# A change to a kernel

A Trainium2 kernel in raw Bass. Each change is traced through the code before it is run; then its result is given, and at the end why.

## The inputs

From the reference program:

~~~python
kernel_name = 'mk_adj_preln_d4_adj_r2_7baa1c'
~~~

The reference program's inputs, by name, type and shape:

~~~text
x: float32 [128, 64, 384]
adj: float32 [128, 64, 64]
L0_gnn_W_left: float32 [2, 384, 384]
L0_gnn_W_right: float32 [2, 384, 384]
L0_gnn_W_lin: float32 [2, 384, 384]
L0_gnn_b_lin: float32 [2, 384]
L0_gnn_ln_a: float32 [2, 384]
L0_gnn_ln_b: float32 [2, 384]
L1_gnn_Wq: float32 [384, 384]
L1_gnn_bq: float32 [384]
L1_gnn_Wk: float32 [384, 384]
L1_gnn_bk: float32 [384]
L1_gnn_Wv: float32 [384, 384]
L1_gnn_bv: float32 [384]
L1_gnn_beta: float32 []
L2_gnn_Wl: float32 [2, 384, 384]
L2_gnn_bl: float32 [2, 384]
L2_gnn_Ws: float32 [2, 384, 384]
L2_gnn_bs: float32 [2, 384]
L2_gnn_Wr: float32 [2, 384, 384]
L2_gnn_br: float32 [2, 384]
L2_gnn_ln_w: float32 [2, 384]
L2_gnn_ln_b: float32 [2, 384]
L3_gnn_Wq: float32 [384, 384]
L3_gnn_Wk: float32 [384, 384]
L3_gnn_Wv: float32 [384, 384]
L3_gnn_bv: float32 [384]
L3_gnn_Wo: float32 [384, 384]
L3_gnn_bo: float32 [384]
~~~

## The kernel

This version passes the check below. Parts that the changes do not touch are left out, as marked.

~~~python
from contextlib import ExitStack
import numpy as np
import concourse.bass as bass
from concourse import mybir
F32 = mybir.dt.float32
F32R = mybir.dt.float32r
ALU = mybir.AluOpType
ACT = mybir.ActivationFunctionType
AX = mybir.AxisListType
P = 128
S = 64
H = 384
C = H // P
B = 128
T = 4
GT = T * P
NG = B * S // GT
HEADS = 12
HD = H // HEADS
HC = P // HD
LOOP = NG // 2 - 1
# ... lines 22 to 32 left out
PHASES = [
    dict(kind="gnn", mats=(0, 1, 2), wT=2, wN=1, rows=(V_L0B0,), cols=(), norm=None, first=True, second=False),
    dict(kind="gnn", mats=(3, 4, 5), wT=2, wN=1, rows=(V_L0B1, V_L0A1, V_L0N1), cols=(V_L0A0, V_L0N0), norm=True,
         first=False, second=True),
    dict(kind="att1", mats=(6, 7, 8), wT=2, wN=1, rows=(V_BV,), cols=(V_BQ, V_BK), norm=None, first=False,
         second=False),
    dict(kind="gcn", mats=(9, 10, 11), wT=0, wN=3, rows=(V_BL0, V_BS0, V_BR0), cols=(), norm=None, first=True,
         second=False),
    dict(kind="gcn", mats=(12, 13, 14), wT=0, wN=3, rows=(V_BL1, V_BS1, V_BR1, V_G1, V_N1), cols=(V_G0, V_N0),
         norm=True, first=False, second=True),
# ... lines 43 to 48 stand in the diff
    def __add__(self, d):
        return Group(self.turn, self.p + d)
    @property
    def par(self):
        return self.p % 2
    @property
    def index(self):
        return self.turn * 2 + self.p
# ... lines 57 to 59 left out
class Steps:
    def __init__(self, sem):
        self.sem, self.per, self.base = sem, 4, LEAD
    def at(self, g, k):
        return g.turn * (2 * self.per) + (g.p * self.per + k + 1 + self.base)
    def next_phase(self):
        self.base += NG * self.per
class Loads:
    def __init__(self, sems):
        self.sems, self.base, self.used = sems, 1, True
    def sem(self, g):
        return self.sems[g.par]
    def at(self, g):
        return g.turn * 16 + 16 * (g.p // 2 + 1 + self.base)
    def next_phase(self):
        self.base += NG // 2 if self.used else 0
def graph_layers(nc, x_in, adj, w_all, v_all, v_cols, beta, masks, x_mid, z_mid, out):
    x_view = [t.rearrange("(g t p) f -> g p t f", p=P, t=T) for t in (x_in, x_mid, z_mid, out)]
    adj_view = adj.rearrange("(g t a) q k -> g a q t k", t=T, a=2)
    adjc_view = adj.rearrange("(g t a) q k -> g (a q) t k", t=T, a=2)
    w_view = w_all.rearrange("m (c p) o -> m p c o", p=P)
    with ExitStack() as ctx:
        def sb(name, shape, dt=F32):
            return ctx.enter_context(nc.sbuf_tensor(name, shape, dt))
        def sem(name):
            return ctx.enter_context(nc.semaphore(name))
        mask = sb("mask", [P, 5, P])
        w_raw = sb("w_raw", [P, C, H])
# ... lines 88 to 94 stand in the diff
        z_sb = sb("z_sb", [P, T, H])
        h_hi = sb("h_hi", [P, C, GT], F32R)
        h_lo = sb("h_lo", [P, C, GT], F32R)
        adjx = sb("adjx", [P, 2, T, P])
        adjc = sb("adjc", [P, 2, T, S])
        biasc = sb("biasc", [P, 2, T, S])
        biasm = sb("biasm", [P, T, S])
        stats = sb("stats", [P, T, 6])
        mv = sb("mv", [P, T, 2])
# ... lines 104 to 115 stand in the diff
        def take(*shape):
            n = int(np.prod(shape))
            view = room[:, at[0]:at[0] + n]
            at[0] += n
# ... lines 120 to 139 left out
        at[0] = 0
        h_full = take(2, C, GT)
        m_T = take(2, C, T, 2, P)
        lin = take(2, T, H)
        at[0] = 2 * C * GT
        lin3 = take(2, 3, T, H)
# ... lines 146 to 151 left out
        d_T = take(2, 2, P)
        junk = take(P)
        c_sb = take(2, H)
# ... lines 155 to 158 left out
        names = ("bn ag ve rstd nb z relu hi lo pp evac_t kxd kxa evac_n s stt mxr absr sub ex sm ri n0 n1 tp pt av o "
                 "olo y xr xb bm bm2 aup alt t1 t2 t3 um nm dd dg dT dT2 cx cc bs ba rp rr vv sq dn rc nbb z1 m1 m2").split()
        st = {n: Steps(sem(f"{n}_done")) for n in names}
# ... lines 162 to 168 stand in the diff
            return ins.then_inc(st[name].sem, 1)
        def after(eng, name, g, k):
# ... lines 171 to 176 stand in the diff
            kind = ph["kind"]
            used = "relu hi lo pp evac_n s ex tp " + {
                "gnn": "evac_t aup alt t1 t2 t3 dd dT cx bs ba rp sq dn rc nbb z1 ",
                "gcn": "um nm dd dg dT dT2 cx cc bs ba rp rr vv sq nbb z1 ",
# ... lines 181 to 213 left out
        def enter(eng, n):
            if n:
                for par in (0, 1):
                    eng.wait_ge(ld["stored"].sems[par], 16 * ld["stored"].base)
# ... lines 218 to 223 left out
        def evac_of_part(eng, ph, g, j):
# ... lines 225 to 228 left out
            elif kind == "gnn" or j < C:
                after(eng, "evac_t", g, j)
            elif j < 2 * C - 1:
                after(eng, "kxd", g, j - C)
# ... lines 233 to 239 stand in the diff
        @block.sync
        def _(sp):
# ... lines 242 to 316 stand in the diff
        def _(pool):
            for s in st.values():
                pool.sem_inc(s.sem, LEAD)
            for s in ld.values():
# ... lines 321 to 327 left out
            for n, ph in phases():
# ... lines 329 to 331 left out
                def norm_root(g):
                    after(pool, "ve", g, 0)
                    after(pool, "z", g, -1)
                    done(nc.gpsimd.tensor_tensor(rstd[:], ve[:], halfs[:, 1], ALU.pow), "rstd")
                if kind.startswith("att"):
                    nc.gpsimd.memset(k_x[:, 1], 0.0).then_inc(room_clear, 1)
                    def shift(g, t):
                        b = t % 2
# ... lines 340 to 347 stand in the diff
                    def norm_low(g, t):
# ... lines 349 to 358 stand in the diff
                    if not ph["norm"]:
# ... lines 360 to 376 stand in the diff
                            if t == 0:
                                pool.wait_ge(ld["adj_in"].sem(g), ld["adj_in"].at(g))
                                pool.wait_ge(ld["adj_in2"].sem(g), ld["adj_in2"].at(g))
                            after(pool, "t1", g, t - 2)
                            done(nc.gpsimd.tensor_tensor(up[:, t % 2], adjx[:, g.par, t], mask[:, K_UP], ALU.mult),
                                 "aup")
# ... lines 383 to 392 left out
                    def affine(g, t):
                        b = t % 2
                        if ph["second"]:
# ... lines 396 to 398 left out
                            done(nc.gpsimd.tensor_tensor(y_sb[:, b], y_sb[:, b], rows[:, ph["wN"] + 1], ALU.add),
                                 "m2")
                    pool.wait_ge(par_in, par_total(n))
                    if not ph["norm"]:
# ... lines 403 to 418 stand in the diff
            pe.wait_ge(boot, 1)
            pe.wait_ge(mask_in, 32)
            ident = mask[:, K_ID]
            for n, ph in phases():
# ... lines 423 to 425 left out
                def turn_h(g, first=False):
                    if ph["norm"]:
                        pe.wait_ge(ld["z_in"].sem(g), ld["z_in"].at(g))
# ... lines 429 to 463 left out
                if kind.startswith("att"):
# ... lines 465 to 477 left out
                    def turn_p(g, t):
                        after(pe, "n0", g, t)
                        after(pe, "n1", g, t)
                        for c in range(C):
                            after(pe, "pt", g, C * t + c - 2)
                            for j in range(HC):
                                mm = nc.tensor.transpose(tp[(C * t + c) % 2][:, j * P:(j + 1) * P],
                                                         px[:, c * HC + j], ident)
                            done(mm, "tp")
# ... lines 487 to 499 left out
                    def finish(g, t):
                        b = t % 2
                        after(pe, "xr", g, t - 1)
                        if kind == "att1":
                            after(pe, "o", g, t)
                            for c in range(C):
                                mm = nc.tensor.transpose(yb[:, c * P:(c + 1) * P], o_T[:, b, c * P:(c + 1) * P], ident)
                        else:
                            after(pe, "olo", g, t)
                            k = 0
                            for c in range(C):
                                for wpart, opart in ((w_hi, o_hi), (w_hi, o_lo), (w_lo, o_hi)):
                                    mm = nc.tensor.matmul(yb[:, 0:H], opart[:, b, c * P:(c + 1) * P],
                                                          wpart[:, 3, c, :], start=(k == 0), stop=(k == 3 * C - 1))
                                    k += 1
                        done(mm, "y")
                    def body(g, one, two):
                        def part(*js):
# ... lines 518 to 549 stand in the diff
                        b = t % 2
                        sc = scores[:, b * 512:(b + 1) * 512]
                        if kind == "gnn":
                            if t == 0:
                                after(pe, "evac_t", g, nT - 1)
                                pe.wait_ge(ld["adj_in"].sem(g), ld["adj_in"].at(g))
                                pe.wait_ge(ld["adj_in2"].sem(g), ld["adj_in2"].at(g))
                            after(pe, "t2", g, t - 2)
                            nc.tensor.transpose(sc[:, 2 * P:3 * P], adjx[:, g.par, t], ident)
                            for c in range(C):
                                mm = nc.tensor.matmul(sc[:, 0:2 * P], h_full[:, g.par, c, t * P:(t + 1) * P],
                                                      m_T[:, g.par, c, t].rearrange("p a k -> p (a k)"),
                                                      start=(c == 0), stop=(c == C - 1))
                        else:
                            after(pe, "relu", g, C - 1)
                            after(pe, "um", g, t - 2)
                            for c in range(C):
                                hh = h_full[:, g.par, c, t * P:(t + 1) * P]
                                mm = nc.tensor.matmul(sc[:, 0:P], hh, hh, start=(c == 0), stop=(c == C - 1))
                        done(mm, "s")
                    def turn_d(g, t):
                        b = t % 2
                        after(pe, "dd", g, t)
                        after(pe, "dT" if kind == "gnn" else "dT2", g, t - 2)
                        done(nc.tensor.transpose(tp[b][:, 0:P], d_sb[:, b], ident), "tp")
                    def mix(g, t):
                        b = t % 2
                        if kind == "gnn":
# ... lines 578 to 592 stand in the diff
                        def part(*js):
# ... lines 594 to 619 stand in the diff
                    pe.wait_ge(room_clear, {"att1": 3, "att3": 6}[kind])
# ... lines 621 to 626 stand in the diff
            act.wait_ge(boot, 1)
            for n, ph in phases():
# ... lines 629 to 636 stand in the diff
                    if t == 0:
                        after(act, "nb", g, 0)
                        after(act, "pp", g + -1, C - 1)
                    settle(act)
                    done(nc.scalar.activation(z_sb[:, t], x_ring[:, bass.ds(g.slot, 1), t].rearrange(
                        "p a f -> p (a f)"), ACT.Identity, bias=negb[:, t:t + 1], scale=rstd[:, t:t + 1]), "z")
# ... lines 643 to 656 left out
                if att:
# ... lines 658 to 678 left out
                    def exps(g, t):
                        after(act, "sub", g, t)
                        done(nc.scalar.activation(s_sb[:, t % 2], s_sb[:, t % 2], ACT.Exp), "ex")
                    def keep_p(g, t):
                        for c in range(C):
                            after(act, "tp", g, C * t + c)
                            if c == 0:
                                after(act, "av", g, t - 1)
                            done(nc.scalar.activation(p_T[:, c], tp[(C * t + c) % 2], ACT.Identity), "pt")
# ... lines 688 to 697 left out
                    def parts_of(g):
                        act.wait_ge(room_clear, {"att1": 3, "att3": 6}[kind])
                        for c in range(C):
# ... lines 701 to 734 stand in the diff
                        src = pp[(g.p * st["pp"].per + C + j) % 2]
                        side, c = divmod(j, C)
                        done(nc.scalar.activation(m_T[:, g.par, c, :, side], src.rearrange("p (t k) -> p t k", k=P),
                                                  ACT.Identity), "evac_t")
                    def exps(g, t):
# ... lines 740 to 750 left out
                    def keep_d(g, t):
                        if kind == "gnn":
                            b = t % 2
                            after(act, "tp", g, t)
                            after(act, "cx", g, t - 2)
                            done(nc.scalar.activation(d_T[:, b, 0], tp[b][:, 0:P], ACT.Identity), "dT")
# ... lines 757 to 763 stand in the diff
                        else:
                            after(act, "xr", g, t - 2)
                            dst = y_sb[:, b]
                        done(nc.scalar.activation(dst, src, ACT.Identity, bias=nscl[:, b:b + 1],
                                                  scale=scl[:, b:b + 1]), "z1")
                    def parts_of(g):
                        for j in range(ph["wT"] * C):
# ... lines 771 to 807 stand in the diff
                    activate(Group(0, 0), c)
                for t in range(T):
                    normed(Group(0, 1), t)
# ... lines 811 to 826 stand in the diff
                    dve.wait_ge(room_clear, {"att1": 3, "att3": 6}[kind])
                def stats_of(g):
                    if ph["norm"]:
                        return
                    dve.wait_ge(ld["x_in"].sem(g), ld["x_in"].at(g))
# ... lines 832 to 844 left out
                def shift_of(g):
                    if ph["norm"]:
                        return
                    after(dve, "rstd", g, 0)
                    after(dve, "z", g, -1)
                    done(nc.vector.scalar_tensor_tensor(out=negb[:], in0=mv[:, :, 0], scalar=-1.0, in1=rstd[:],
                                                        op0=ALU.mult, op1=ALU.mult), "nb")
                def split(g, c):
                    src = h_tmp[:, c] if att else h_full[:, g.par, c]
# ... lines 854 to 859 left out
                def keep_nat(g, i):
                    m, t = divmod(i, T)
                    k = C + ph["wT"] * C + i
                    after(dve, "pp", g, k)
# ... lines 864 to 876 stand in the diff
                        k = 2 * C + c
                        after(dve, "pp", g, k)
                        src = pp[(g.p * st["pp"].per + k) % 2]
# ... lines 880 to 888 left out
                    def bias_of(g):
                        dve.wait_ge(ld["adj_in"].sem(g), ld["adj_in"].at(g))
# ... lines 891 to 933 left out
                    def low_o(g, t):
                        if kind == "att3":
                            b = t % 2
                            after(dve, "o", g, t)
                            done(nc.vector.tensor_tensor(o_lo[:, b], ob[:, 0:H], o_hi[:, b].bitcast(F32),
                                                         ALU.subtract), "olo")
                    def add_x(g, t):
                        x_t = x_ring[:, bass.ds(g.slot, 1), t].rearrange("p a f -> p (a f)")
                        if t == 0:
                            dve.wait_ge(ld["x_in"].sem(g), ld["x_in"].at(g))
# ... lines 944 to 948 left out
                    def parts_of(g):
                        keep_k(g, 0)
                        keep_k(g, 1)
# ... lines 952 to 992 stand in the diff
                        sc = scores[:, b * 512:(b + 1) * 512]
                        after(dve, "s", g, t)
                        if kind == "gnn":
# ... lines 996 to 1013 left out
                    def soft_b(g, t):
                        b = t % 2
                        if t == 0:
                            dve.wait_ge(ld["adj_in"].sem(g), ld["adj_in"].at(g))
                            dve.wait_ge(ld["adj_in2"].sem(g), ld["adj_in2"].at(g))
# ... lines 1019 to 1030 left out
                    def keep_d(g, t):
                        if kind == "gcn":
                            b = t % 2
                            after(dve, "tp", g, t)
                            after(dve, "cx", g, t - 2)
                            done(nc.vector.tensor_tensor(d_T[:, b, 0], tp[b][:, 0:P], mask[:, K_LOW], ALU.mult), "dT")
                            done(nc.vector.tensor_tensor(d_T[:, b, 1], tp[b][:, 0:P], mask[:, K_SUP], ALU.mult),
                                 "dT2")
                    def ctx_a(g, t):
# ... lines 1040 to 1046 stand in the diff
                                                                scalar=diag[:, b1], in1=src, op0=ALU.mult,
                                                                op1=ALU.add), "cc")
                            after(dve, "cc", g, t)
                            src = c_sb[:, b]
# ... lines 1051 to 1086 left out
                    def add_x(g, t):
                        if ph["second"]:
                            b = t % 2
                            x_t = x_ring[:, bass.ds(g.slot, 1), t].rearrange("p a f -> p (a f)")
                            if t == 0:
                                dve.wait_ge(ld["x_in"].sem(g), ld["x_in"].at(g))
# ... lines 1093 to 1098 left out
                    def body(g, one, two):
                        nT = ph["wT"] * C
                        def nat(*js):
# ... lines 1102 to 1147 stand in the diff
                shift_of(Group(0, 0))
                stats_of(Group(0, 1))
                for c in range(C):
                    split(Group(0, 0), c)
                shift_of(Group(0, 1))
# ... lines 1153 to 1158 stand in the diff
    same = (r[:, None] // S) == (r[None, :] // S)
    m = np.zeros((5, P, P), np.float32)
# ... lines 1161 to 1172 left out
    mats = []
# ... lines 1174 to 1203 left out
~~~

## The check

Each version is built for the chip and then run in the instruction-level simulator with its race detector on. The run must end, and the outputs must be finite and agree with the reference within bounds. A version can fail by a data race, a semaphore race, a deadlock, NaN or inf, wrong values, a read of memory that it has not written, or a refusal by the build. The simulator fills memory that was never written with NaN and refuses most reads of bytes that still belong to an earlier tile.

## Change 1, to the kernel above

~~~diff
--- before.py
+++ after.py
@@ -43,6 +43,7 @@
     dict(kind="att3", mats=(15, 16, 17, 18), wT=2, wN=1, rows=(V_BV3, V_BO3), cols=(), norm=None, first=False,
          second=False),
 ]
+COLS = [r for ph in PHASES for r in ph["cols"]]
 class Group:
     def __init__(self, turn, p):
         self.turn, self.p = turn, p
@@ -88,7 +89,7 @@
         w_hi = sb("w_hi", [P, 4, C, H], F32R)
         w_lo = sb("w_lo", [P, 4, C, H], F32R)
         rows = sb("rows", [P, 5, H])
-        cols = sb("cols", [P, 2, C])
+        cols_all = sb("cols_all", [P, len(COLS), C])
         beta_sb = sb("beta_sb", [P, 1])
         halfs = sb("halfs", [P, 2, T])
         x_ring = sb("x_ring", [P, 4, T, H])
@@ -104,12 +105,13 @@
         ve = sb("ve", [P, T])
         rstd = sb("rstd", [P, T])
         negb = sb("negb", [P, T])
-        ROOM = 25600
+        ROOM = 25440
         room = sb("room", [P, ROOM])
         psum = ctx.enter_context(nc.psum_tensor("psum", [P, 8, 512], F32))
         pp = [psum[:, b, :] for b in (0, 1)]
         scores = psum[:, 2:4, :].rearrange("p a b -> p (a b)")
         tp = [psum[:, b, :] for b in (4, 5)]
+        obs = [psum[:, b, :] for b in (6, 7)]
         ob = psum[:, 6, :]
         yb = psum[:, 7, :]
         at = [0]
@@ -162,7 +164,7 @@
         ld = {n: Loads([sem(f"{n}_even"), sem(f"{n}_odd")]) for n in "x_in z_in adj_in adj_in2 stored".split()}
         settled = sem("settled")
         boot, mask_in, par_in = sem("boot"), sem("mask_in"), sem("par_in")
-        w_in, w_used, w_split, room_clear = sem("w_in"), sem("w_used"), sem("w_split"), sem("room_clear")
+        col_in, w_in, w_split, room_clear = sem("col_in"), sem("w_in"), sem("w_split"), sem("room_clear")
         init_done = sem("init_done")
         A = {n: s.at for n, s in st.items()}
         def done(ins, name):
@@ -171,6 +173,10 @@
             eng.wait_ge(st[name].sem, A[name](g, k))
         def settle(eng):
             eng.sem_inc(settled, 1)
+        def tile_at(g, u, one):
+            if u < T:
+                return [(g, u)]
+            return [(g + 1, u - T)] if one else []
         def n_parts(ph):
             return ph["wT"] * C + ph["wN"] * T
         def set_per(ph):
@@ -233,7 +239,7 @@
             else:
                 after(eng, "kxa", g, 0)
         def par_total(n):
-            return 16 * sum(len(p["rows"]) + len(p["cols"]) for p in PHASES[:n + 1])
+            return 16 * sum(len(p["rows"]) for p in PHASES[:n + 1])
         def w_total(n):
             return sum(len(p["mats"]) for p in PHASES[:n + 1])
         block = ctx.enter_context(nc.Block())
@@ -242,75 +248,84 @@
             sp.wait_ge(boot, 1)
             sp.dma_start(mask[:], masks.rearrange("m p f -> p m f")).then_inc(mask_in, 16)
             sp.dma_start(beta_sb[:], beta.to_broadcast([P, 1])).then_inc(mask_in, 16)
-            n_par, n_w = 0, 0
+            for i, r in enumerate(COLS):
+                sp.dma_start(cols_all[:, i], v_cols[r]).then_inc(col_in, 16)
             for n, ph in phases():
                 xs, zs = x_view[0 if n < 2 else 1], x_view[2]
                 xd = x_view[3] if n == len(PHASES) - 1 else x_view[1]
                 from_z = ph["norm"] is not None
                 enter(sp, n)
-                def load_x(g):
+                def load_x(src, g, index):
                     sp.wait_ge(ld["stored"].sem(g), ld["stored"].at(g + -4))
                     sp.dma_start(x_ring[:, bass.ds(g.slot, 1)].rearrange("p a t f -> p (a t) f"),
-                                 xs[bass.ds(g.index, 1)].rearrange("a p t f -> p (a t) f")).then_inc(
+                                 src[bass.ds(index, 1)].rearrange("a p t f -> p (a t) f")).then_inc(
                                      ld["x_in"].sem(g), 16)
-                def load_z(g):
+                def load_z(g, index):
                     after(sp, "pp", g + -1, C - 1)
-                    sp.dma_start(z_sb[:], zs[bass.ds(g.index, 1)].rearrange("a p t f -> p (a t) f")).then_inc(
+                    sp.dma_start(z_sb[:], zs[bass.ds(index, 1)].rearrange("a p t f -> p (a t) f")).then_inc(
                         ld["z_in"].sem(g), 16)
-                def load_adj(g):
+                def load_adj(ph, g, index):
                     if ph["kind"].startswith("att"):
-                        sp.dma_start(adjc[:, g.par], adjc_view[bass.ds(g.index, 1)].rearrange(
+                        sp.dma_start(adjc[:, g.par], adjc_view[bass.ds(index, 1)].rearrange(
                             "a p t k -> p (a t) k")).then_inc(ld["adj_in"].sem(g), 16)
                     else:
                         for a in (0, 1):
                             sp.dma_start(adjx[a * S:(a + 1) * S, g.par, :, a * S:(a + 1) * S],
-                                         adj_view[bass.ds(g.index, 1), a].rearrange("z q t k -> q (z t) k")).then_inc(
+                                         adj_view[bass.ds(index, 1), a].rearrange("z q t k -> q (z t) k")).then_inc(
                                              (ld["adj_in"] if a == 0 else ld["adj_in2"]).sem(g), 16)
-                for m, w in enumerate(ph["mats"]):
-                    if n_w:
-                        sp.wait_ge(w_split, 2 * n_w)
-                    sp.dma_start(w_raw[:], w_view[w]).then_inc(w_in, 16)
-                    n_w += 1
-                    if m == 0:
-                        for g in range(4):
-                            if g < 3:
-                                g_ = Group(g // 2, g % 2)
-                                sp.dma_start(x_ring[:, g], xs[g]).then_inc(ld["x_in"].sem(g_), 16) if g < 2 else None
+                def load_w(n, m):
+                    first = w_total(n - 1) + m
+                    if first:
+                        sp.wait_ge(w_split, 2 * first)
+                    sp.dma_start(w_raw[:], w_view[PHASES[n]["mats"][m]]).then_inc(w_in, 16)
+                if n == 0:
+                    load_w(n, 0)
+                    for g in range(2):
+                        sp.dma_start(x_ring[:, g], xs[g]).then_inc(ld["x_in"].sem(Group(0, g)), 16)
+                    for m in range(1, len(ph["mats"])):
+                        load_w(n, m)
                 sp.wait_ge(init_done, 2)
                 for i, r in enumerate(ph["rows"]):
                     sp.dma_start(rows[:, i], v_all[r:r + 1, :].to_broadcast([P, H])).then_inc(par_in, 16)
-                for i, r in enumerate(ph["cols"]):
-                    sp.dma_start(cols[:, i], v_cols[r]).then_inc(par_in, 16)
-                n_par += len(ph["rows"]) + len(ph["cols"])
+                if n == 0:
+                    load_adj(ph, Group(0, 0), 0)
+                    load_adj(ph, Group(0, 1), 1)
+                    for g in (2, 3):
+                        g_ = Group(0, g)
+                        sp.wait_ge(ld["x_in"].sem(g_), ld["x_in"].at(g_ + -2))
+                        sp.dma_start(x_ring[:, g], xs[g]).then_inc(ld["x_in"].sem(g_), 16)
                 if from_z:
-                    sp.dma_start(z_sb[:], zs[0]).then_inc(ld["z_in"].sem(Group(0, 0)), 16)
-                load_adj(Group(0, 0))
-                load_adj(Group(0, 1))
-                if from_z:
-                    load_z(Group(0, 1))
-                for g in (2, 3):
-                    g_ = Group(0, g)
-                    sp.wait_ge(ld["x_in"].sem(g_), ld["x_in"].at(g_ + -2))
-                    sp.dma_start(x_ring[:, g], xs[g]).then_inc(ld["x_in"].sem(g_), 16)
+                    load_z(Group(0, 1), 1)
                 def body(g, one, two):
                     if from_z and two:
-                        load_z(g + 2)
+                        load_z(g + 2, (g + 2).index)
                     after(sp, "z1" if ph["first"] else "xb" if ph["kind"] == "att3" else "xr", g, T - 1)
                     dst = zs if ph["first"] else xd
                     sp.dma_start(dst[bass.ds(g.index, 1)].rearrange("a p t f -> p (a t) f"),
                                  x_ring[:, bass.ds(g.slot, 1)].rearrange("p a t f -> p (a t) f")).then_inc(
                                      ld["stored"].sem(g), 16)
                     if two:
-                        load_adj(g + 2)
+                        load_adj(ph, g + 2, (g + 2).index)
                 with sp.Fori(0, LOOP - 1) as turn:
                     for p in (0, 1):
                         g = Group(turn, p)
                         body(g, True, True)
-                        load_x(g + 4)
-                for p in (0, 1):
-                    body(Group(LOOP - 1, p), True, True)
-                body(Group(LOOP, 0), True, False)
-                body(Group(LOOP, 1), False, False)
+                        load_x(xs, g + 4, (g + 4).index)
+                nxt = PHASES[n + 1] if n + 1 < len(PHASES) else None
+                for k in range(4):
+                    g = Group(LOOP - 1 + k // 2, k % 2)
+                    if nxt and k == 2:
+                        load_w(n + 1, 0)
+                        if nxt["norm"]:
+                            load_z(g + 2, 0)
+                    if nxt and k == 3:
+                        for m in range(1, len(nxt["mats"])):
+                            load_w(n + 1, m)
+                    body(g, k < 3, k < 2)
+                    if nxt:
+                        load_x(x_view[0 if n < 1 else 1], g + 4, k)
+                        if k >= 2:
+                            load_adj(nxt, g + 2, k - 2)
             for par in (0, 1):
                 sp.wait_ge(ld["stored"].sems[par], 16 * ld["stored"].base)
         @block.gpsimd
@@ -340,8 +355,7 @@
                         after(pool, "mxr", g, t)
                         if kind == "att3":
                             after(pool, "absr", g, t)
-                        if t != 1:
-                            after(pool, "n1", g, t - 2 if t else -1)
+                        after(pool, "n1", g, t - 1)
                         done(nc.gpsimd.tensor_tensor(s_sb[:, b], s_sb[:, b],
                                                      mx[:, b].unsqueeze(2).to_broadcast([P, HEADS, S]),
                                                      ALU.subtract), "sub")
@@ -349,10 +363,7 @@
                         b = t % 2
                         after(pool, "ri", g, t)
                         after(pool, "tp", g, C * t - 1)
-                        if t < 3:
-                            after(pool, "sub", g, t + 1)
-                        else:
-                            after(pool, "n1", g, t - 1)
+                        after(pool, "sub", g, t)
                         done(nc.gpsimd.tensor_tensor(px[S:P, :, S:P], s_sb[S:P, b],
                                                      rinv[S:P, b].unsqueeze(2).to_broadcast([S, HEADS, S]),
                                                      ALU.mult), "n1")
@@ -360,17 +371,17 @@
                         norm_root(Group(0, 0))
                         norm_root(Group(0, 1))
                     def body(g, one, two):
-                        shift(g, 0)
-                        shift(g, 1)
-                        norm_low(g, 0)
-                        if two:
-                            after(pool, "n1", g, 0)
-                            norm_root(g + 2)
-                        shift(g, 2)
-                        norm_low(g, 1)
-                        shift(g, 3)
-                        norm_low(g, 2)
-                        norm_low(g, 3)
+                        for t in range(T):
+                            for v in tile_at(g, t + 1, one):
+                                norm_low(*v)
+                            for v in tile_at(g, t + 2, one):
+                                shift(*v)
+                            if t == 0 and two:
+                                norm_root(g + 2)
+                                after(pool, "rstd", g + 2, 0)
+                    shift(Group(0, 0), 0)
+                    norm_low(Group(0, 0), 0)
+                    shift(Group(0, 0), 1)
                 else:
                     if kind == "gnn":
                         def upper(g, t):
@@ -403,16 +414,17 @@
                         norm_root(Group(0, 0))
                         norm_root(Group(0, 1))
                     def body(g, one, two):
-                        if kind == "gnn":
-                            for t in (0, 1):
-                                upper(g, t)
-                        if two and not ph["norm"]:
-                            norm_root(g + 2)
                         for t in range(T):
+                            if kind == "gnn":
+                                for v in tile_at(g, t + 2, one):
+                                    upper(*v)
+                            if t == 0 and two and not ph["norm"]:
+                                norm_root(g + 2)
                             root_of(g, t)
-                            if kind == "gnn" and t + 2 < T:
-                                upper(g, t + 2)
                             affine(g, t)
+                    if kind == "gnn":
+                        upper(Group(0, 0), 0)
+                        upper(Group(0, 0), 1)
                 sweep(pool, body)
         @block.tensor
         def _(pe):
@@ -518,32 +530,23 @@
                             for j in js:
                                 if one:
                                     project(g + 1, j)
-                        score(g, 0)
-                        part(0)
-                        score(g, 1)
-                        part(1, 2)
-                        turn_p(g, 0)
-                        part(3)
-                        mix(g, 0)
-                        score(g, 2)
-                        part(4)
-                        finish(g, 0)
-                        turn_p(g, 1)
-                        part(5)
-                        mix(g, 1)
-                        score(g, 3)
-                        part(6)
-                        finish(g, 1)
-                        turn_p(g, 2)
-                        part(7)
-                        mix(g, 2)
-                        part(8)
-                        finish(g, 2)
+                        def ahead(t):
+                            for v in tile_at(g, t + 2, one):
+                                score(*v)
+                        for t in (0, 1, 2):
+                            turn_p(g, t)
+                            part(3 * t)
+                            mix(g, t)
+                            ahead(t)
+                            part(3 * t + 1)
+                            finish(g, t)
+                            part(3 * t + 2)
+                        turn_p(g, 3)
                         part(9)
+                        mix(g, 3)
                         if two:
                             turn_h(g + 2)
-                        turn_p(g, 3)
-                        mix(g, 3)
+                        ahead(3)
                         finish(g, 3)
                 else:
                     def score(g, t):
@@ -578,15 +581,15 @@
                             after(pe, "dT", g, t)
                             if t == 0:
                                 after(pe, "evac_n", g, T - 1)
-                            after(pe, "z1", g, t - 1)
-                            mm = nc.tensor.matmul(ob[:, 0:H], d_T[:, b, 0], lin[:, g.par, t], start=True, stop=True)
+                            after(pe, "z1", g, t - 2)
+                            mm = nc.tensor.matmul(obs[b][:, 0:H], d_T[:, b, 0], lin[:, g.par, t], start=True, stop=True)
                         else:
                             after(pe, "dT2", g, t)
                             if t == 0:
                                 after(pe, "evac_n", g, 3 * T - 1)
-                            after(pe, "cc", g, t - 1)
-                            nc.tensor.matmul(ob[:, 0:H], d_T[:, b, 0], lin3[:, g.par, 0, t], start=True, stop=False)
-                            mm = nc.tensor.matmul(ob[:, 0:H], d_T[:, b, 1], lin3[:, g.par, 2, t], start=False,
+                            after(pe, "cc", g, t - 2)
+                            nc.tensor.matmul(obs[b][:, 0:H], d_T[:, b, 0], lin3[:, g.par, 0, t], start=True, stop=False)
+                            mm = nc.tensor.matmul(obs[b][:, 0:H], d_T[:, b, 1], lin3[:, g.par, 2, t], start=False,
                                                   stop=True)
                         done(mm, "cx")
                     def body(g, one, two):
@@ -594,26 +597,29 @@
                             for j in js:
                                 if one:
                                     project(g + 1, j)
-                        score(g, 0)
-                        part(0)
-                        score(g, 1)
-                        part(1)
-                        turn_d(g, 0)
-                        part(2, 3)
-                        mix(g, 0)
-                        score(g, 2)
-                        turn_d(g, 1)
-                        part(4, 5)
-                        mix(g, 1)
-                        score(g, 3)
-                        turn_d(g, 2)
-                        part(6, 7)
+                        def ahead(t):
+                            for v in tile_at(g, t + 2, one):
+                                score(*v)
+                        def turn_next(t):
+                            for v in tile_at(g, t + 1, one):
+                                turn_d(*v)
+                        for t in (0, 1):
+                            mix(g, t)
+                            ahead(t)
+                            part(3 * t, 3 * t + 1)
+                            turn_next(t)
+                            part(3 * t + 2)
                         mix(g, 2)
+                        part(6)
+                        ahead(2)
+                        part(7)
+                        turn_next(2)
                         part(*range(8, nP))
                         if two:
                             turn_h(g + 2)
-                        turn_d(g, 3)
                         mix(g, 3)
+                        ahead(3)
+                        turn_next(3)
                 turn_h(Group(0, 0), first=True)
                 pe.wait_ge(w_split, 2 * w_total(n))
                 if kind.startswith("att"):
@@ -621,6 +627,10 @@
                 for j in range(nP):
                     project(Group(0, 0), j)
                 turn_h(Group(0, 1))
+                score(Group(0, 0), 0)
+                score(Group(0, 0), 1)
+                if not kind.startswith("att"):
+                    turn_d(Group(0, 0), 0)
                 sweep(pe, body)
         @block.scalar
         def _(act):
@@ -629,8 +639,8 @@
                 kind = ph["kind"]
                 att = kind.startswith("att")
                 enter(act, n)
-                if ph["cols"]:
-                    act.wait_ge(par_in, par_total(n))
+                act.wait_ge(col_in, 16 * len(COLS))
+                cols = cols_all[:, COLS.index(ph["cols"][0]):] if ph["cols"] else None
                 def normed(g, t):
                     if ph["norm"]:
                         return
@@ -701,34 +711,38 @@
                             keep_q(g, c)
                         keep_k(g)
                     def body(g, one, two):
+                        def ahead(t):
+                            for v in tile_at(g, t + 2, one):
+                                exps(*v)
+                        keep_p(g, 0)
                         if one:
                             keep_q(g + 1, 0)
-                        exps(g, 0)
+                        keep_o(g, 0)
                         if one:
                             keep_q(g + 1, 1)
+                        ahead(0)
+                        if one:
                             keep_q(g + 1, 2)
-                        keep_p(g, 0)
-                        exps(g, 1)
-                        keep_o(g, 0)
                         keep_p(g, 1)
-                        exps(g, 2)
+                        keep_o(g, 1)
+                        if two:
+                            normed(g + 2, 0)
+                        ahead(1)
                         if one:
                             keep_k(g + 1)
+                        keep_p(g, 2)
+                        keep_o(g, 2)
                         if two:
-                            normed(g + 2, 0)
                             normed(g + 2, 1)
-                        keep_o(g, 1)
-                        keep_p(g, 2)
-                        exps(g, 3)
-                        if two:
                             normed(g + 2, 2)
                             normed(g + 2, 3)
-                        keep_o(g, 2)
+                        ahead(2)
+                        keep_p(g, 3)
+                        keep_o(g, 3)
                         if two:
                             for c in range(C):
                                 activate(g + 2, c)
-                        keep_p(g, 3)
-                        keep_o(g, 3)
+                        ahead(3)
                 else:
                     def keep_m(g, j):
                         after(act, "pp", g, C + j)
@@ -757,7 +771,7 @@
                     def scaled(g, t):
                         b = t % 2
                         after(act, "nbb", g, t)
-                        src = ob[:, 0:H] if kind == "gnn" else c_sb[:, b]
+                        src = obs[b][:, 0:H] if kind == "gnn" else c_sb[:, b]
                         if ph["first"]:
                             dst = x_ring[:, bass.ds(g.slot, 1), t].rearrange("p a f -> p (a f)")
                             settle(act)
@@ -771,37 +785,34 @@
                             keep_m(g, j)
                     def body(g, one, two):
                         gnn = kind == "gnn" and one
-                        if gnn:
-                            keep_m(g + 1, 0)
-                        exps(g, 0)
-                        if gnn:
-                            keep_m(g + 1, 1)
-                        keep_d(g, 0)
-                        exps(g, 1)
-                        if gnn:
-                            keep_m(g + 1, 2)
-                            keep_m(g + 1, 3)
-                        scaled(g, 0)
-                        keep_d(g, 1)
-                        exps(g, 2)
-                        if gnn:
-                            keep_m(g + 1, 4)
-                            keep_m(g + 1, 5)
-                        if two:
-                            normed(g + 2, 0)
-                            normed(g + 2, 1)
-                        scaled(g, 1)
-                        keep_d(g, 2)
-                        exps(g, 3)
-                        if two:
-                            normed(g + 2, 2)
-                            normed(g + 2, 3)
+                        def ahead(t):
+                            for v in tile_at(g, t + 2, one):
+                                exps(*v)
+                        def keep_next(t):
+                            for v in tile_at(g, t + 1, one):
+                                keep_d(*v)
+                        for t in (0, 1):
+                            if gnn:
+                                keep_m(g + 1, 3 * t)
+                            ahead(t)
+                            scaled(g, t)
+                            if gnn:
+                                keep_m(g + 1, 3 * t + 1)
+                            keep_next(t)
+                            if gnn:
+                                keep_m(g + 1, 3 * t + 2)
+                            if two:
+                                normed(g + 2, 2 * t)
+                                normed(g + 2, 2 * t + 1)
                         scaled(g, 2)
+                        ahead(2)
+                        keep_next(2)
                         if two:
                             for c in range(C):
                                 activate(g + 2, c)
-                        keep_d(g, 3)
                         scaled(g, 3)
+                        ahead(3)
+                        keep_next(3)
                 for t in range(T):
                     normed(Group(0, 0), t)
                 for c in range(C):
@@ -811,16 +822,21 @@
                 parts_of(Group(0, 0))
                 for c in range(C):
                     activate(Group(0, 1), c)
+                exps(Group(0, 0), 0)
+                exps(Group(0, 0), 1)
+                if not att:
+                    keep_d(Group(0, 0), 0)
                 sweep(act, body)
         @block.vector
         def _(dve):
             dve.wait_ge(boot, 1)
             dve.wait_ge(mask_in, 32)
-            n_w = 0
             for n, ph in phases():
                 kind = ph["kind"]
                 att = kind.startswith("att")
                 enter(dve, n)
+                dve.wait_ge(col_in, 16 * len(COLS))
+                cols = cols_all[:, COLS.index(ph["cols"][0]):] if ph["cols"] else None
                 if att:
                     nc.vector.memset(k_x[:, 0], 0.0).then_inc(room_clear, 1)
                     nc.vector.memset(px[:], 0.0).then_inc(room_clear, 1)
@@ -864,13 +880,24 @@
                     src = pp[(g.p * st["pp"].per + k) % 2][:, 0:H]
                     dst = v_att[:, g.par, t] if att else lin[:, g.par, t] if kind == "gnn" else lin3[:, g.par, m, t]
                     done(nc.vector.tensor_tensor(dst, src, rows[:, m], ALU.add), "evac_n")
-                for m in range(len(ph["mats"])):
-                    n_w += 1
-                    dve.wait_ge(w_in, 16 * n_w)
+                def split_w(n, m):
+                    k = w_total(n - 1) + m + 1
+                    dve.wait_ge(w_in, 16 * k)
                     nc.vector.tensor_copy(w_hi[:, m], w_raw[:]).then_inc(w_split, 1)
-                    dve.wait_ge(w_split, 2 * n_w - 1)
+                    dve.wait_ge(w_split, 2 * k - 1)
                     nc.vector.tensor_tensor(w_lo[:, m], w_raw[:], w_hi[:, m].bitcast(F32),
                                             ALU.subtract).then_inc(w_split, 1)
+                def next_w(g, t, one):
+                    if one or n + 1 == len(PHASES):
+                        return
+                    if t == 0:
+                        after(dve, "pp", g, st["pp"].per - 1)
+                    for m in range(len(PHASES[n + 1]["mats"])):
+                        if min(m, T - 1) == t:
+                            split_w(n + 1, m)
+                if n == 0:
+                    for m in range(len(ph["mats"])):
+                        split_w(0, m)
                 if att:
                     scale = SCALE1 if kind == "att1" else SCALE3
                     def keep_k(g, c):
@@ -952,41 +979,51 @@
                         for i in range(T):
                             keep_nat(g, i)
                     def body(g, one, two):
-                        soft_a(g, 0)
+                        def ahead_a(t):
+                            for v in tile_at(g, t + 2, one):
+                                soft_a(*v)
+                        def ahead_b(t):
+                            for v in tile_at(g, t + 1, one):
+                                soft_b(*v)
+                        ahead_b(0)
+                        low_o(g, 0)
+                        ahead_a(0)
                         if two:
                             stats_of(g + 2)
-                        soft_a(g, 1)
-                        soft_b(g, 0)
+                        add_x(g, 0)
+                        next_w(g, 0, one)
+                        ahead_b(1)
                         if one:
                             keep_k(g + 1, 0)
-                        low_o(g, 0)
-                        soft_a(g, 2)
-                        soft_b(g, 1)
+                        low_o(g, 1)
                         if one:
                             keep_k(g + 1, 1)
-                        add_x(g, 0)
+                        ahead_a(1)
                         if two:
                             shift_of(g + 2)
-                        low_o(g, 1)
-                        soft_a(g, 3)
-                        soft_b(g, 2)
+                        add_x(g, 1)
+                        next_w(g, 1, one)
+                        ahead_b(2)
                         if one:
                             keep_nat(g + 1, 0)
-                        add_x(g, 1)
+                        low_o(g, 2)
+                        ahead_a(2)
                         if one:
                             keep_nat(g + 1, 1)
-                        low_o(g, 2)
-                        soft_b(g, 3)
+                        add_x(g, 2)
                         if one:
                             keep_nat(g + 1, 2)
-                        add_x(g, 2)
+                        next_w(g, 2, one)
+                        ahead_b(3)
                         if one:
                             keep_nat(g + 1, 3)
+                        low_o(g, 3)
                         if two:
                             for c in range(C):
                                 split(g + 2, c)
-                        low_o(g, 3)
+                        ahead_a(3)
                         add_x(g, 3)
+                        next_w(g, 3, one)
                 else:
                     def soft_a(g, t):
                         b = t % 2
@@ -1040,7 +1077,7 @@
                         b = t % 2
                         b1 = slice(b, b + 1)
                         after(dve, "cx", g, t)
-                        src = ob[:, 0:H]
+                        src = obs[b][:, 0:H]
                         if kind == "gcn":
                             after(dve, "z1", g, t - 2)
                             done(nc.vector.scalar_tensor_tensor(out=c_sb[:, b], in0=lin3[:, g.par, 1, t],
@@ -1102,46 +1139,51 @@
                             for j in js:
                                 if one and j >= nT:
                                     keep_nat(g + 1, j - nT)
-                        soft_a(g, 0)
-                        nat(0)
-                        soft_a(g, 1)
-                        soft_b(g, 0)
-                        nat(1)
-                        keep_d(g, 0)
-                        soft_b(g, 1)
-                        nat(2)
-                        if two:
-                            stats_of(g + 2)
-                        nat(3)
-                        ctx_a(g, 0)
-                        soft_a(g, 2)
-                        keep_d(g, 1)
-                        ctx_b(g, 0)
-                        if two:
-                            shift_of(g + 2)
-                        nat(4)
-                        soft_b(g, 2)
-                        nat(5)
-                        ctx_a(g, 1)
-                        soft_a(g, 3)
-                        keep_d(g, 2)
-                        ctx_b(g, 1)
-                        add_x(g, 0)
+                        def ahead_a(t):
+                            for v in tile_at(g, t + 2, one):
+                                soft_a(*v)
+                        def ahead_b(t):
+                            for v in tile_at(g, t + 1, one):
+                                soft_b(*v)
+                        def keep_next(t):
+                            for v in tile_at(g, t + 1, one):
+                                keep_d(*v)
+                        for t in (0, 1):
+                            ahead_b(t)
+                            ctx_a(g, t)
+                            ahead_a(t)
+                            nat(3 * t)
+                            ctx_b(g, t)
+                            nat(3 * t + 1)
+                            keep_next(t)
+                            if t:
+                                add_x(g, 0)
+                            nat(3 * t + 2)
+                            if two and t == 0:
+                                stats_of(g + 2)
+                            if two and t == 0:
+                                shift_of(g + 2)
+                            next_w(g, t, one)
+                        ahead_b(2)
+                        ctx_a(g, 2)
                         nat(6)
-                        soft_b(g, 3)
+                        ahead_a(2)
+                        ctx_b(g, 2)
                         nat(7)
-                        ctx_a(g, 2)
-                        nat(8)
-                        ctx_b(g, 2)
+                        keep_next(2)
                         add_x(g, 1)
-                        nat(*range(9, n_parts(ph)))
+                        next_w(g, 2, one)
+                        nat(*range(8, n_parts(ph)))
+                        ahead_b(3)
                         if two:
                             for c in range(C):
                                 split(g + 2, c)
-                        keep_d(g, 3)
+                        ctx_a(g, 3)
+                        ahead_a(3)
+                        ctx_b(g, 3)
                         add_x(g, 2)
-                        ctx_a(g, 3)
-                        ctx_b(g, 3)
+                        keep_next(3)
+                        next_w(g, 3, one)
                         add_x(g, 3)
                 dve.wait_ge(par_in, par_total(n))
                 stats_of(Group(0, 0))
@@ -1153,6 +1195,13 @@
                 parts_of(Group(0, 0))
                 for c in range(C):
                     split(Group(0, 1), c)
+                soft_a(Group(0, 0), 0)
+                if att:
+                    soft_b(Group(0, 0), 0)
+                soft_a(Group(0, 0), 1)
+                if not att:
+                    soft_b(Group(0, 0), 0)
+                    keep_d(Group(0, 0), 0)
                 sweep(dve, body)
 def _masks():
     r = np.arange(P)
~~~

### Trace

1. The hunks in order.
- `COLS` is new. `cols` becomes `cols_all` [P, 6, 3] on its own semaphore `col_in`. `ROOM` falls from 25600 to 25440.
- `obs` names PSUM banks 6 and 7. `w_used` goes and `tile_at` is added. `par_total` counts rows only.
- SP: the next phase's x, z, adj and weights are loaded in the last four groups.
- Pool: `sub`/`n1` waits change, and the att and gnn bodies run ahead by one or two tiles. `norm_root(g + 2)` sits at t == 0.
- PE, ACT and DVE get new prologues, and new body orders that run into g + 1. `next_w` splits the next weights in the last group.

2. Space. The printed buffers without room come to 640+1152+4608+4608+1920+18+1+8+6144+1536+1536+1536+1024+512+512+256+24+8+12 = 26055 words. With 25440 that is 51495 words, or 205980 bytes; before it was 26043+25600 = 51643 words, or 206572. The total shrinks by 592 bytes. Whether the room views still end inside 25440 rests partly on `take` lines left out.

3. Columns. Is `cols_all` written before a read? SP issues six DMAs with `.then_inc(col_in, 16)`, and ACT and DVE wait for `16 * len(COLS)` = 96, the full total. att3 has no columns and gets `None`; it had none loaded before either. `par_in` now receives 16 per row, which matches `par_total`.

4. x prefetch. NG = 16 and LOOP = 7. The loop runs turns 0 to 5, groups 0 to 11, and loads groups 4 to 15. The tail k = 0..3 handles groups 12 to 15 and loads next-phase groups 0 to 3. `load_x(..., g + 4, k)` waits for `stored` of g itself, so the slot is free. The source is `x_view[0 if n < 1 else 1]`: x_in for phase 1, x_mid from phase 2, agreeing with `xs`.
Can two loads of one parity share `x_in` in flight? Load k = 2 is issued after the store of group 14 has fully counted, and that store follows load k = 0 on the same queue. The Trainium skill's DMA page says the semaphore write lands only after every earlier write of that SDMA engine, and both 128-partition transfers use all 16 engines. This closes.

5. z and adj prefetch. At k = 2 `load_z(g + 2, 0)` waits for `pp` of group 15, C-1, so the last transposes have read `z_sb`. Group 15's turn is in PE's body of 13, and its x was loaded at g = 11, so SP's wait does not hold up its own supply. `load_adj(nxt, g + 2, k - 2)` follows tile T-1 of g, after the last printed reads of that parity.

6. Weights. At k = 3 SP waits for the split of m-1. DVE does the splits in `next_w(15, t)` after `after(dve, "pp", g, st["pp"].per - 1)`, when no projection reads `w_hi` any more. Only att3's `finish` reads matrix 3 later, and it is the last phase. DVE's split of m-1 needs nothing that SP has still to issue, so this wait ends.

7. Banks 6 and 7. `mix(g, t)` waits for `z1` (gnn) or `cc` (gcn) of t - 2, which last used `obs[b]`. `finish`, which writes `yb`, runs only in att phases, and `enter` waits for all stores between phases.

8. PE counts. In gnn, parts run 0,1,2 / 3,4,5 / 6 / 7 / 8,9 and then `turn_h(g + 2)`; gcn ends at 11 and att at 9. The `pp` order is kept. `turn_d` comes as (g,1), (g,2), (g,3), (g+1,0), after (0,0) in the prologue, so `tp` counts in order too.

9. Pool in att. In body t = 0: `norm_low(g, 1)`, `shift(g, 2)`, `norm_root(g + 2)`. DVE runs `ahead_b(0)`, `low_o`, `ahead_a(0)`, `stats_of(g + 2)`. Each supplier is reached before DVE needs `rstd` in `shift_of`, so the att order holds.

10. Pool in gnn and gcn, phase 0, group 0, `two` true, `norm` None. The pool queue is `upper(0, 2)`, then `norm_root(g + 2)` for group 2, then `root_of(0, 0)`, `affine(0, 0)`. `upper` waits for `t1` of tile 0, supplied in the DVE prologue. `norm_root` begins with `after(pool, "ve", g, 0)`, so pool stands there until DVE has run `stats_of` of group 2, and `root_of(0, 0)` stands behind it.

11. Where is `stats_of` of group 2 on DVE? Body t = 0 reads `ahead_b(t)`, `ctx_a(g, t)`, `ahead_a(t)`, `nat(3 * t)`, `ctx_b(g, t)`, `nat`, `keep_next(t)`, `nat`, and only then `if two and t == 0: stats_of(g + 2)`. So `ctx_b(0, 0)` precedes it. Does `ctx_b` need pool's `root_of` of the same tile? Both bodies are left out. What is printed: `root_of(g, t)` runs per tile on pool before `affine`; `rp` and `nbb` are tile steps; the powers printed are on pool; ACT's `scaled` waits for `nbb`, its bias, which belongs after the per-tile root. The split into `ctx_a` and `ctx_b`, with other work between, fits a wait for pool there.

12. The removed order supports this. Before, DVE ran `stats_of(g + 2)` before `ctx_a(g, 0)`, and pool ran `norm_root(g + 2)` before `root_of(g, 0)`: the same sequence on both queues. The diff keeps pool's sequence but puts DVE's `stats_of` behind `ctx_b(g, 0)`. With the inferred wait, DVE in `ctx_b(0, 0)` waits for the root of (0, 0), and pool waits for `ve` of group 2, which sits later on DVE's queue. The queues are in order, so neither moves. The prologue provides statistics only for groups 0 and 1, so no earlier increment meets pool's wait.

13. Could another engine break the circle? ACT and PE produce neither `ve` nor the tile root. ACT would stop at `scaled(0, 0)` on `nbb`, PE a few instructions later, and SP on `z1`. The norm phase avoids the circle through `not ph["norm"]`, but phase 0 comes first, and gcn phase 3 has the same form.

14. Forecast. Prefetch, weights, banks and counts close on their waits. The one fault found is the circle between pool's `norm_root(g + 2)` before `root_of(g, 0)` and DVE's `ctx_b(g, 0)` before `stats_of(g + 2)`. It would be met in the first body of the first phase on every schedule. One inferred link is that `ctx_b` waits for `root_of`, in lines left out. A hang is expected.

Verdict before the run: it deadlocks (chance of passing: 17 in 100).

### Result

The version deadlocked.

~~~text
DeadlockException: Deadlock detected!
simulate(): machine quiescent with 5 timeline(s) still parked — deadlock:
  Core 0: DVE waits for PL, PL waits for DVE.
  The program has branches, so an instruction said to be still to come may never run.
  Core 0: DVE is stuck at I-10547 (EventSemaphore, just before kernel.py:1114): sq_done (Sem152) is 32 and must be >= 33. PL I-1076 (TensorTensor, kernel.py:399) would add 1, but comes 3 instructions after I-1069, where PL is stuck; 63 more instructions would add to it.
  Core 0: PL is stuck at I-1069 (RegisterAlu, just before kernel.py:350): ve_done (Sem102) is 34 and must be >= 35. DVE I-10614 (TensorScalarPtr, kernel.py:860) would add 1, but comes 25 instructions after I-10547, where DVE is stuck; 13 more instructions would add to it.
  Core 0: ACT is stuck at I-8136 (EventSemaphore, just before kernel.py:781): nbb_done (Sem155) is 32 and must be >= 33. DVE I-10555 (TensorScalarPtr, kernel.py:1122) would add 1, but comes 5 instructions after I-10547, where DVE is stuck; 63 more instructions would add to it.
  Core 0: PE is stuck at I-2291 (EventSemaphore, just before kernel.py:585): dT_done (Sem143) is 33 and must be >= 34. ACT I-8158 (Activation, kernel.py:770) would add 1, but comes 7 instructions after I-8136, where ACT is stuck; 62 more instructions would add to it.
  Core 0: SP is stuck at I-15757 (FusedRegOps, just before kernel.py:304): z1_done (Sem156) is 32 and must be >= 36. ACT I-8147 (Activation, kernel.py:781) would add 1, but comes 2 instructions after I-8136, where ACT is stuck; 63 more instructions would add to it.
~~~

## Trying a fix

Steps 10 to 12 found it. PL waits for `ve_done` 35 in `norm_root(g + 2)`; DVE, in `ctx_b(g, 0)`, waits for `sq_done` 33, which PL adds three instructions later in `root_of(g, 0)`. DVE's `ve` lies 25 instructions behind. A repair must put `root_of(g, 0)` before `norm_root(g + 2)`, matching DVE's new order.

~~~diff
--- before.py
+++ after.py
@@ -419,7 +419,7 @@
                                 for v in tile_at(g, t + 2, one):
                                     upper(*v)
+                            root_of(g, t)
                             if t == 0 and two and not ph["norm"]:
                                 norm_root(g + 2)
-                            root_of(g, t)
                             affine(g, t)
                     if kind == "gnn":
~~~

Pool then supplies `sq` of tile 0 before it waits for `ve`, so DVE passes `ctx_b`, runs `stats_of`, and finds `rstd` supplied for `shift_of`. ACT's `z` of the group before lies in its earlier body. Counts and space stay unchanged, and both gnn and gcn phases take this branch. The att order already closes. The remaining risk is a race or a second circle in the reordered bodies, hidden until now because the first body never ended. Chance of passing: 70 in 100.

The patched version passed the check.

The run confirms the circle is gone; the patched version was not run on a chip. It cures the order, giving up only Pool's early `norm_root(g + 2)`. "A repair must put" is too strong: DVE's `stats_of(g + 2)` ahead of `ctx_b(g, 0)` would likely serve. Placing the `sq` wait in `ctx_b` and the `sq` increment in `root_of` rests on left-out lines. For group 0, the earlier `z` comes from `normed(Group(0, 1), t)`, before ACT's first body.

## Why change 1 failed

Two in-order queues that exchange results must keep those exchanges in compatible order. Before the change they did: DVE ran `stats_of(g + 2)` ahead of `ctx_a(g, 0)`, and Pool ran `norm_root(g + 2)` ahead of `root_of(g, 0)`.

A chip would very likely hang too (not run). The PSUM page of the Trainium skill gives VectorE and GpSimdE strict FIFO queues, and its debugging page lists unsatisfiable semaphore waits as a cause of hangs.

The trace in hindsight. The forecast was right. Step 12 decided it, from the order found in steps 10 and 11.

The link that `ctx_b` waits for the tile's root was inferred from left-out bodies in step 11. The message confirms a DVE wait on `sq`, supplied by Pool, ahead of the `ve` increment, though it does not name `ctx_b`. Step 13's followers also hold: ACT on `nbb`, PE on `dT`, SP on `z1`. Step 10's supplier of `t1` also lay in left-out lines; Pool did get past it.

Step 2 left the `take` sum open, and steps 3 to 9 covered parts that the deadlocked run could not test to the end. The patched version passed with those parts unchanged.

To carry over. When a hand-pipelined kernel moves work for a later group on one in-order queue, compare its place relative to the current tile's exchange on the partner queue. If one engine waits for the later group before supplying the current tile, and the other does the reverse, both stop.
